# A change to a kernel

A Trainium2 kernel in Tile for eight cores. Each change is traced through the code before it is run; then its result is given, and at the end why.

## The inputs

From the reference program:

~~~python
kernel_name = 'mk_perceiver_d1_seqx_r2_0fbcc1'
~~~

The reference program's inputs, by name, type and shape, before any split over the cores:

~~~text
x: bfloat16 [1, 256, 512]
ctx_1024: bfloat16 [1, 25088, 512]
L0_xattn_Wk: bfloat16 [512, 512]
L0_xattn_Wv: bfloat16 [512, 512]
L0_xattn_bv: bfloat16 [512]
L0_xattn_Wq: bfloat16 [512, 512]
L0_xattn_bq: bfloat16 [512]
L0_xattn_Wo: bfloat16 [512, 512]
L0_xattn_bo: bfloat16 [512]
L0_attn_W1: bfloat16 [512, 512]
L0_attn_W2: bfloat16 [512, 512]
L0_attn_bias: bfloat16 [512]
L0_attn_embeddings_table: bfloat16 [21, 512]
L0_ffn_router_w: bfloat16 [8, 512]
L0_ffn_expert_bias: bfloat16 [8]
L0_ffn_w1: bfloat16 [8, 1024, 512]
L0_ffn_w3: bfloat16 [8, 1024, 512]
L0_ffn_w2: bfloat16 [8, 512, 1024]
L0_ffn_sw1: bfloat16 [2, 1024, 512]
L0_ffn_sw3: bfloat16 [2, 1024, 512]
L0_ffn_sw2: bfloat16 [2, 512, 1024]
~~~

## The kernel

This version passes the check below. Parts that the changes do not touch are left out, as marked.

~~~python
import numpy as np
from concourse import mybir
import concourse.bass as bass
from concourse.masks import make_identity
BF = mybir.dt.bfloat16
F = mybir.dt.float32
U = mybir.dt.uint32
I32 = mybir.dt.int32
AF = mybir.ActivationFunctionType
ALU = mybir.AluOpType
AX = mybir.AxisListType
ENG = mybir.EngineType
G8 = [list(range(8))]
EIGHT = ("core_a", "core_b", "hbm")
EPS = 1e-5
KEYS = 3136
SCALE = 512.0 ** -0.5
OP, STAGE = 0, 1
W = 36
def input_shard_spec():
    return {
        "ctx_1024": (None, EIGHT, None),
        "L0_xattn_Wo": (EIGHT, None),
        "L0_xattn_bo": (EIGHT,),
        "L0_ffn_w1": (None, EIGHT, None),
        "L0_ffn_w3": (None, EIGHT, None),
        "L0_ffn_w2": (None, None, EIGHT),
        "L0_ffn_sw1": (None, EIGHT, None),
        "L0_ffn_sw3": (None, EIGHT, None),
        "L0_ffn_sw2": (None, None, EIGHT),
    }
def _tables():
    t = np.zeros((8, 128, W + 256), np.float32)
    for r in range(8):
        t[r, :, 0:W] = (16 * r - 20 + np.arange(W) >= 0)[None, :]
        for f in range(64):
            d = 64 * r + f
            h, j, two = d // 256, (d % 256) // 2, d % 2
            t[r, j, W + (2 * h + two) * 64 + f] = 1.0
    return t
def kernel(tc, ins, outs):
    nc = tc.nc
    x = ins["x"]
    ctx = ins["ctx_1024"]
    out = outs[0]
    tab = nc.inline_tensor(_tables(), name="rank_tables")
    V, A, T, P_ = nc.vector, nc.scalar, nc.tensor, nc.gpsimd
    SY = mybir.DependencyInfo(mybir.DependencyClass.Sync, mybir.DependencyReason.DATA)
    def after(dma, on):
        tc.add_manual_dep(dma.ins, on.ins.name, SY, reason="keep the DMA queues short for an exchange")
    with (
        tc.sbuf_pool(name="c", bufs=1) as cp,
        tc.psum_pool(name="s", bufs=5) as ps,
        tc.psum_pool(name="o", bufs=2) as po,
        tc.psum_pool(name="m", bufs=1) as pm,
        tc.manual_schedule(),
    ):
        def sb(shape, dt, name, bufs=1):
            return cp.tile(shape, dt, name=name, bufs=bufs)
        def st():
            return ps.tile([128, 512], F, name="s")
        def mt():
            return pm.tile([128, 512], F, name="m")
        def bcopy(dst, src):
            V.tensor_scalar(dst.bitcast(U), src.bitcast(U), 0, None, op0=ALU.bitwise_or)
        def acopy(dst, src):
            A.copy(dst.bitcast(BF), src.bitcast(BF))
        def hcopy(dst, src):
            bcopy(dst[:, 0:256], src[:, 0:256])
            acopy(dst[:, 256:512], src[:, 256:512])
        wqs = ins["L0_xattn_Wq"][:, :].rearrange("(c p) d -> p c d", p=128)
        wq = [sb([128, 4, 256], BF, f"wq{h}") for h in range(2)]
        A.dma_start(out=wq[0][:], in_=wqs[:, :, 0:256])
        A.dma_start(out=wq[1][:, 0:2, :], in_=wqs[:, 0:2, 256:512])
        brow = sb([2, 512], BF, "brow")
        A.dma_start(out=brow[0:1, :], in_=ins["L0_xattn_bq"][:].unsqueeze(0))
        A.dma_start(out=wq[1][:, 2:4, :], in_=wqs[:, 2:4, 256:512])
        A.dma_start(out=brow[1:2, :], in_=ins["L0_xattn_bv"][:].unsqueeze(0))
        busy = sb([128, 512], BF, "busy")
        V.memset(busy[:], 1.0)
        warmup = [po.tile([128, 512], F, name="o")[:]]
        def keep_clock(n):
            for _ in range(n):
                T.matmul(warmup[0], lhsT=busy[:, 0:128], rhs=busy[:], start=True, stop=True)
        keep_clock(6)
        idb = sb([128, 128], BF, "idb")
        make_identity(nc, idb[:])
        idf = sb([128, 128], F, "idf")
        make_identity(nc, idf[:])
        mean_w = sb([128, 128], BF, "mean_w")
        V.memset(mean_w[:], 1.0 / 512.0)
        ones = sb([128, 128], F, "ones")
        V.memset(ones[:], 1.0)
        onesb = sb([128, 128], BF, "onesb")
        V.memset(onesb[:], 1.0)
        mhalf = sb([32, 1], F, "mhalf")
        V.memset(mhalf[:], -0.5)
        ebz = sb([128, 8], BF, "ebz")
        V.memset(ebz[:], 0.0)
        ct = sb([128, 512], BF, "ctxt")
        V.memset(ct[:], 0.0)
        bvb = sb([128, 4, 128], BF, "bvb")
        V.memset(bvb[:], 0.0)
        wo = sb([128, 512], BF, "wo")
        V.memset(wo[:], 0.0)
        bo = sb([128, 64], BF, "bo")
        V.memset(bo[:], 0.0)
        pr = sb([128, 2, 3328], BF, "pr")
        V.memset(pr[:, :, KEYS:], 0.0)
        warm = sb([1, 8], F, "warm")
        V.memset(warm[:], 1.0)
        A.activation(warm[:, 0:1], warm[:, 1:2], AF.Exp)
        iot = sb([128, 8], F, "iot")
        for e in range(8):
            P_.memset(iot[:, e : e + 1], float(e))
        pid = nc.sync.partition_id()
        xo = sb([32, 512], BF, "xo")
        nc.sync.dma_start(out=xo[:], in_=x[0, bass.ds(pid * 32, 32), :])
        cs = []
        def load_ctx(t):
            c = sb([128, 1024], BF, f"ctx{t}")
            cs.append(c)
            return nc.sync.dma_start(
                out=c[:], in_=ctx[0, 256 * t : 256 * t + 256, :].rearrange("(p two) d -> p (two d)", two=2)
            )
        load_ctx(0)
        wk = sb([128, 4, 512], BF, "wk")
        nc.sync.dma_start(out=wk[:], in_=ins["L0_xattn_Wk"][:, :].rearrange("(c p) d -> p c d", p=128))
        nc.sync.dma_start(out=ct[0:64, :], in_=ctx[0, 3072:3136, :])
        for t in range(1, 3):
            load_ctx(t)
        nc.sync.dma_start(out=wo[0:64, :], in_=ins["L0_xattn_Wo"][:, :])
        c3 = sb([128, 1024], BF, "ctx3")
        cs.append(c3)
        src3 = ctx[0, 768:1024, :].rearrange("(p two) d -> p two d", two=2)
        def load_half(two):
            return nc.sync.dma_start(out=c3[:, 512 * two : 512 * two + 512], in_=src3[:, two, :])
        load_half(0)
        cT, cP = {}, {}
        def ctx_transpose(t, halves=(0, 1)):
            if 0 in halves:
                if t % 2 == 0:
                    cT[t // 2] = sb([128, 2, 512], F, "k4", 8)
                cP[t] = st()
            dst = cT[t // 2][:, t % 2, :]
            pt = cP[t]
            for two in halves:
                for h in range(2):
                    o = (2 * h + two) * 128
                    T.transpose(
                        pt[:, o : o + 128], cs[t][:, two * 512 + 256 * h : two * 512 + 256 * h + 256].bitcast(F), idf[:]
                    )
            if 1 in halves:
                (bcopy if t % 2 else acopy)(dst, pt[:])
        stt = sb([32, 6], F, "stt")
        mv = sb([32, 2], F, "mv")
        V.bn_stats(stt[:], xo[:])
        V.bn_aggr(mv[:], stt[:])
        rs0 = sb([32, 1], F, "rs0")
        ve0 = sb([32, 1], F, "ve0")
        V.tensor_scalar(ve0[:], mv[:, 1:2], EPS, None, op0=ALU.add)
        P_.tensor_tensor(rs0[:], ve0[:], mhalf[:], op=ALU.pow)
        xn = sb([32, 512], BF, "xn")
        wqT = sb([128, 2, 512], F, "wqT")
        def wq_transpose(h, eng):
            pt = st()
            for c in range(4):
                T.transpose(pt[:, c * 128 : c * 128 + 128], wq[h][:, c, :].bitcast(F), idf[:])
            eng(wqT[:, h, :], pt[:])
        wq_transpose(0, acopy)
        pt = st()
        ptb = pt[:].bitcast(BF)
        for c in range(4):
            T.transpose(ptb[:, c * 2 : c * 2 + 2], brow[:, c * 128 : c * 128 + 128], idb[0:2, 0:2])
        bcol = sb([128, 4, 2], F, "bcol")
        A.copy(bcol[:], ptb[:, 0:8].rearrange("p (c k) -> p c k", k=2))
        V.tensor_scalar(xn[:], xo[:], mv[:, 0:1], rs0[:, 0:1], op0=ALU.subtract, op1=ALU.mult)
        wq_transpose(1, bcopy)
        wqTb = wqT[:].bitcast(BF).rearrange("p h (e two) -> p h e two", two=2)
        pt = st()
        ptb = pt[:].bitcast(BF)
        for ci in range(4):
            h, two = ci // 2, ci % 2
            T.transpose(ptb[:, ci * 32 : ci * 32 + 32], xn[:, 256 * h + two : 256 * h + 256 : 2], idb[0:32, 0:32])
        xnT = sb([128, 4, 32], BF, "xnT")
        A.copy(xnT[:], ptb[:, 0:128].rearrange("p (c t) -> p c t", c=4))
        ctx_transpose(0)
        pq = mt()
        for m in range(4):
            for ci in range(4):
                h, two = ci // 2, ci % 2
                T.matmul(
                    pq[:, m * 32 : m * 32 + 32],
                    lhsT=wqTb[:, h, m * 128 : m * 128 + 128, two],
                    rhs=xnT[:, ci, :],
                    start=(ci == 0),
                    stop=(ci == 3),
                )
        qpT = sb([128, 4, 32], BF, "qpT")
        V.tensor_tensor(
            qpT[:],
            pq[:, 0:128].rearrange("p (m t) -> p m t", m=4),
            bcol[:, 0:4, 0:1].to_broadcast([128, 4, 32]),
            op=ALU.add,
        )
        V.tensor_copy(bvb[:, :, 0], bcol[:, :, 1])
        keep_clock(1)
        pq2 = mt()
        for ci in range(4):
            h, two = ci // 2, ci % 2
            for m in range(4):
                T.matmul(
                    pq2[:, ci * 32 : ci * 32 + 32],
                    lhsT=wk[:, m, 256 * h + two : 256 * h + 256 : 2],
                    rhs=qpT[:, m, :],
                    start=(m == 0),
                    stop=(m == 3),
                )
        qk_own = sb([128, 32, 4], BF, "qk_own")
        qk_ready = V.tensor_scalar(
            qk_own[:].rearrange("p t c -> p c t"), pq2[:, 0:128].rearrange("p (c t) -> p c t", c=4), SCALE, None, op0=ALU.mult
        )
        ctT = sb([128, 2, 128], F, "ctT")
        pt = st()
        for h in range(2):
            T.transpose(pt[:, 128 * h : 128 * h + 128], ct[:, 256 * h : 256 * h + 256].bitcast(F), idf[:])
        acopy(ctT[:].rearrange("j h k -> j (h k)"), pt[:, 0:256])
        qk = sb([128, 8, 32, 4], BF, "qk")
        with tc.collective(replica_groups=G8, shared_outs=[qk[:]], sems=1) as cc:
            (r,) = cc.sems
            inc = cc.remote_dma_broadcast_einops(
                qk[:].rearrange("p r t c -> p r (t c)"), qk_own[:].rearrange("p t c -> p (t c)"), remote_sem=r,
                repeat="R p f -> S p R f",
            )
            cc.wait_inc(r, inc, acquire=[qk[:]])
        qkv = qk[:].rearrange("p r t c -> p (r t) c")
        after(load_half(1), qk_ready)
        for t in range(4, 12):
            load_ctx(t)
        xw = []
        for g in range(2):
            w = sb([W, 512], BF, f"xw{g}")
            if g == 0:
                nc.sync.dma_start(out=w[0:4, :], in_=x[0, bass.ds(((pid * 4 + 59) % 64) * 4, 4), :])
                nc.sync.dma_start(out=w[4:20, :], in_=x[0, bass.ds(((pid + 15) % 16) * 16, 16), :])
                nc.sync.dma_start(out=w[20:36, :], in_=x[0, bass.ds(pid * 16, 16), :])
            else:
                nc.sync.dma_start(out=w[:], in_=x[0, bass.ds(pid * 16 + 108, W), :])
            xw.append(w)
        ew = sb([30, 512], BF, "ew")
        nc.sync.dma_start(out=ew[0:21, :], in_=ins["L0_attn_embeddings_table"][:, :])
        nc.sync.dma_start(out=ew[21:22, :], in_=ins["L0_attn_bias"][:].unsqueeze(0))
        nc.sync.dma_start(out=ew[22:30, :], in_=ins["L0_ffn_router_w"][:, :])
        rt = sb([128, W + 256], F, "rt")
        nc.sync.dma_start(out=rt[:], in_=tab[bass.ds(pid, 1), :, :].rearrange("o p f -> p (o f)"))
        wv = sb([128, 4, 512], BF, "wv")
        nc.sync.dma_start(out=wv[:], in_=ins["L0_xattn_Wv"][:, :].rearrange("(c p) d -> p c d", p=128))
        nc.sync.dma_start(out=bo[0:1, :], in_=ins["L0_xattn_bo"][:].unsqueeze(0))
        nc.sync.dma_start(out=ebz[0:1, :], in_=ins["L0_ffn_expert_bias"][:].unsqueeze(0))
        UO = [4, 0, 1, 2, 3]
        w13n, w2n = {}, {}
        def load_moe(u):
            w = sb([128, 2, 2, 512], BF, f"w13_{u}")
            first = None
            for k, (nm_, snm) in enumerate((("L0_ffn_w1", "L0_ffn_sw1"), ("L0_ffn_w3", "L0_ffn_sw3"))):
                src = ins[snm][0:2, :, :] if u == 4 else ins[nm_][2 * u : 2 * u + 2, :, :]
                d = nc.sync.dma_start(out=w[:, k], in_=src.rearrange("e p d -> p e d"))
                first = first or d
            w13n[u] = w
            w = sb([128, 4, 2, 128], BF, f"w2_{u}")
            src = ins["L0_ffn_sw2"][0:2, :, :] if u == 4 else ins["L0_ffn_w2"][2 * u : 2 * u + 2, :, :]
            for e in range(2):
                nc.sync.dma_start(out=w[:, :, e, :], in_=src[e].rearrange("(p i) k -> p i k", i=4))
            w2n[u] = w
            return first
        load_moe(4)
        load_moe(0)
        wa = []
        def rows_transpose():
            pt = mt()
            ptb = pt[:].bitcast(BF)
            for ci in range(4):
                h, two = ci // 2, ci % 2
                T.transpose(ptb[:, ci * 32 : ci * 32 + 30], ew[:, 256 * h + two : 256 * h + 256 : 2], idb[0:30, 0:30])
            A.copy(ewT[:], ptb[:, 0:128].rearrange("p (c k) -> p c k", c=4)[:, :, 0:30])
        ewT = sb([128, 4, 30], BF, "ewT")
        rwT = ewT[:, :, 22:30]
# ... lines 288 to 290 left out
        ls = sb([128, 2, 8], F, "ls")
        def softmax_part(b, i, s_ap, k0, n, mid=None):
            if i == 0:
                V.tensor_reduce(nm[:, b, 0:1], s_ap, axis=AX.X, op=ALU.max, negate=True)
            else:
                V.tensor_reduce(cm[:, b, i : i + 1], s_ap, axis=AX.X, op=ALU.max, negate=True)
                V.tensor_tensor(nm[:, b, i : i + 1], nm[:, b, i - 1 : i], cm[:, b, i : i + 1], op=ALU.min)
            if mid:
                mid()
            A.activation(
                pr[:, b, k0 : k0 + n], s_ap, AF.Exp, bias=nm[:, b, i : i + 1], accum_out=ls[:, b, i : i + 1]
            )
        def scores(b, i, before=None, mid=None):
            s = st()
            for t in range(2):
                v = cT[i][:, t, :].bitcast(BF).rearrange("j (h two p d) -> j h p two d", h=2, two=2, d=2)
                for ci in range(4):
                    T.matmul(
                        s[:, t * 256 : t * 256 + 256].rearrange("q (p two) -> q p two", two=2),
                        lhsT=qkv[:, 128 * b : 128 * b + 128, ci],
                        rhs=v[:, ci // 2, :, :, ci % 2],
                        start=(ci == 0),
                        stop=(ci == 3),
                    )
            if before:
                before()
            softmax_part(b, i + 1, s[:], 512 * i, 512, mid)
        fs = sb([128, 2, 8], F, "fs")
        fl = sb([128, 2, 8], F, "fl")
        stat = [sb([128, 2], F, f"stat{b}") for b in range(2)]
        def factors(b):
            A.activation(fs[:, b, 0:7], nm[:, b, 0:7], AF.Exp, bias=nm[:, b, 6:7], scale=-1.0)
        def stats(b):
            V.tensor_copy(stat[b][:, 0:1], nm[:, b, 6:7])
            return V.scalar_tensor_tensor(
                fl[:, b, 0:7], fs[:, b, 0:7], 1.0, ls[:, b, 0:7], op0=ALU.mult, op1=ALU.mult,
                accum_out=stat[b][:, 1:2],
            )
        def rescale(b, eng, chunks=(1, 2, 3, 4, 5, 0)):
            for i in chunks:
                k0, n = (3072, 64) if i == 0 else (512 * (i - 1), 512)
                eng.tensor_scalar(pr[:, b, k0 : k0 + n], pr[:, b, k0 : k0 + n], fs[:, b, i : i + 1], None, op0=ALU.mult)
        ctx_transpose(1)
        ctx_transpose(2)
        pt = mt()
        ptb = pt[:].bitcast(BF)
        for m in range(4):
            T.transpose(ptb[:, m * 128 : m * 128 + 128], wo[:, m * 128 : m * 128 + 128], idb[:])
        woT = sb([128, 4, 64], BF, "woT")
        V.tensor_copy(woT[:], ptb[:, 0:512].rearrange("p (m o) -> p m o", m=4)[:, :, 0:64])
        ctx_transpose(3, (0,))
        s = st()
        v = ctT[:].bitcast(BF).rearrange("j h (k d) -> j h k d", d=2)
        for b in range(2):
            for ci in range(4):
                T.matmul(
                    s[:, b * 64 : b * 64 + 64],
                    lhsT=qkv[:, 128 * b : 128 * b + 128, ci],
                    rhs=v[:, ci // 2, 0:64, ci % 2],
                    start=(ci == 0),
                    stop=(ci == 3),
                )
        for b in range(2):
            softmax_part(b, 0, s[:, b * 64 : b * 64 + 64], 3072, 64)
        for i in range(5):
            scores(0, i, lambda: ctx_transpose(2 * i + 3, (0, 1) if i else (1,)), (lambda: ctx_transpose(2 * i + 4)) if i < 4 else rows_transpose)
        scores(0, 5, mid=lambda: factors(0))
        gbc = [None, None]
        gws = [None, None]
        def stats_exchange(b):
            alls = sb([128, 9, 2], F, f"alls{b}")
            with tc.collective(replica_groups=G8, shared_outs=[alls[:, 0:8]], sems=1) as cc:
                (r,) = cc.sems
                inc = cc.remote_dma_broadcast_einops(alls[:, 0:8], stat[b][:], remote_sem=r, repeat="R p f -> S p R f")
                cc.wait_inc(r, inc, acquire=[alls[:, 0:8]])
            return alls
        def stats_max(b, alls):
            gm = sb([128, 1], F, f"gm{b}")
            ge = sb([128, 9], F, f"ge{b}")
            V.tensor_copy(alls[:, 8, :], stat[b][:])
            V.tensor_reduce(gm[:], alls[:, 0:8, 0], axis=AX.X, op=ALU.min)
            A.activation(ge[:], alls[:, :, 0], AF.Exp, bias=gm[:], scale=-1.0)
            return ge
        def stats_global(b, alls, ge):
            gl = sb([128, 8], F, f"gl{b}")
            lt = sb([128, 1], F, f"lt{b}")
            gw = sb([128, 128], F, f"gw{b}")
            V.scalar_tensor_tensor(
                gl[:], ge[:, 0:8], 1.0, alls[:, 0:8, 1], op0=ALU.mult, op1=ALU.mult, accum_out=lt[:]
            )
            yield OP
            V.reciprocal(lt[:], lt[:])
            yield OP
# ... lines 384 to 386 left out
        def stats_spread(b):
            pg = mt()
            T.matmul(pg[:, 0:128], lhsT=gws[b][:], rhs=idf[:], start=True, stop=True)
            g = sb([128, 128], F, f"gbc{b}")
            V.tensor_copy(g[:], pg[:, 0:128])
            gbc[b] = g
# ... lines 393 to 395 left out
        def window_transpose():
            pt = st()
            ptb = pt[:].bitcast(BF).rearrange("p (g f) -> p g f", g=2)
            for g in range(2):
                for ci in range(4):
                    h, two = ci // 2, ci % 2
                    T.transpose(ptb[:, g, ci * W : ci * W + W], xw[g][:, 256 * h + two : 256 * h + 256 : 2], idb[0:W, 0:W])
            src = [ptb[:, g, 0 : 4 * W].rearrange("p (c t) -> p c t", c=4) for g in range(2)]
            yield
            A.copy(xwT[1][:], src[1])
            V.tensor_tensor(xwT[0][:], src[0], rt[:, 0:W].unsqueeze(1).to_broadcast([128, 4, W]), op=ALU.mult)
            yield
        OT = []
        for g in range(2):
            OT.append(sb([128, 148, 4], BF, f"OT{g}"))
        P_.memset(OT[0][:, 0:20, :], 0.0)
        prf = pr[:].bitcast(F)
        pTs, oo, ob = [{}, {}], [], []
        def p_transpose_part(b, g, eng):
            if g == 0:
                if b == 0:
                    o = po.tile([128, 512], F, name="o")
                    oo.append([o[:, 128 * c : 128 * c + 128] for c in range(4)])
                else:
                    o = [po.tile([128, 512], F, name="o") for _ in range(2)]
                    oo.append([o[c // 2][:, 128 * (c % 2) : 128 * (c % 2) + 128] for c in range(4)])
                ob.append(o)
            pt = st()
            if g == 3:
                pT = sb([128, 1, 128], BF, "pT3", 2)
                pTs[b][g] = pT[:].unsqueeze(3)
                T.transpose(pt[:, 0:64].bitcast(BF), pr[:, b, 3072:3200], idb[:])
                eng(pT[:].bitcast(F).rearrange("p t q -> p (t q)"), pt[:, 0:64])
                return
            pT = sb([128, 4, 128], F, f"pT{g}", 2)
            pTs[b][g] = (pT[:].bitcast(BF).rearrange("p t (q two) -> p t q two", two=2))
            for k in range(4):
                t = 4 * g + k
                T.transpose(pt[:, k * 128 : k * 128 + 128], prf[:, b, 128 * t : 128 * t + 128], idf[:])
            eng(pT[:].rearrange("p t q -> p (t q)"), pt[:])
        KG = [range(0, 4), range(4, 8), range(8, 12), range(12, 13)]
        def o_group(b, g, cs_=range(4)):
            for c in cs_:
                for t in KG[g]:
                    for two in range(2 if t < 12 else 1):
                        src = cs[t] if t < 12 else ct
                        T.matmul(
                            oo[b][c],
                            lhsT=src[:, two * 512 + 128 * c : two * 512 + 128 * c + 128],
                            rhs=pTs[b][g][:, t - KG[g][0], :, two],
                            start=(g == 0 and c in ((0,), (0, 2))[b] and t == 0 and two == 0), stop=(g == (3, 1)[b]),
                            skip_group_check=True,
                        )
        def o_evac(b, h=0):
            n = 2 if b else 4
            src = ob[1][h][:, 0:256] if b else ob[0][:]
            V.tensor_tensor(
                OT[b][:, 20:148, 2 * h : 2 * h + n].rearrange("p t c -> p c t"),
                src.rearrange("p (c t) -> p c t", c=n),
                gbc[b].unsqueeze(1).to_broadcast([128, n, 128]),
                op=ALU.mult,
            )
        w13T, w2T = {}, {}
        copier = [acopy]
        def fillers():
            for i, u in enumerate(UO):
                dst = sb([128, 2, 512], F, "k4", 8)
                for k in range(2):
                    pt = st()
                    for h in range(2):
                        for e in range(2):
                            o = (2 * h + e) * 128
                            T.transpose(pt[:, o : o + 128], w13n[u][:, k, e, 256 * h : 256 * h + 256].bitcast(F), idf[:])
                    copier[0](dst[:, k, :], pt[:])
                    if k == 1:
                        w13T[u] = dst[:].bitcast(BF).rearrange(
# ... lines 472 to 474 left out
                if i % 2 == 0:
                    w2t = sb([128, 2, 512], F, "k4", 8)
                pt = st()
                for k in range(4):
                    T.transpose(
                        pt[:, k * 128 : k * 128 + 128], w2n[u][:, k].rearrange("p e k -> p (e k)").bitcast(F), idf[:]
                    )
                copier[0](w2t[:, i % 2, :], pt[:])
                w2T[u] = w2t[:, i % 2, :].bitcast(BF).rearrange("k (d s) -> k d s", s=2)
                yield
        fill = fillers()
        def FA(n=1):
            copier[0] = acopy
            for _ in range(n):
                next(fill, None)
        pending = []
        def FD(n=1):
            copier[0] = lambda dst, src: pending.append((dst, src))
            for _ in range(n):
                next(fill, None)
        def flush(n=4):
            while pending and n:
                acopy(*pending.pop(0))
                n -= 1
        def FV(n=1):
            copier[0] = bcopy
            for _ in range(n):
                next(fill, None)
        rescale(0, V, (1, 2))
        stats(0)
        alls0 = stats_exchange(0)
        scores(1, 0)
        def first_group():
            p_transpose_part(0, 0, bcopy)
            rescale(0, V, (3, 4))
        scores(1, 1, first_group)
        rescale(0, P_, (5, 0))
        pw = mt()
        for c in range(4):
            for m in range(4):
# ... lines 515 to 518 left out
        for m in range(4):
            T.matmul(pw[:, 256:320], lhsT=bvb[:, m, :], rhs=woT[:, m, :], start=(m == 0), stop=False)
        T.matmul(pw[:, 256:320], lhsT=idb[:], rhs=bo[:], start=False, stop=True)
        vo_own = sb([128, 5, 64], BF, "vo_own")
        vo_ready = A.copy(vo_own[:], pw[:, 0:320].rearrange("p (c o) -> p c o", c=5))
        for nm_ in ("L0_attn_W1", "L0_attn_W2"):
            w = sb([128, 4, 512], BF, nm_)
            for h in range(2):
                d = nc.sync.dma_start(
                    out=w[:, 2 * h : 2 * h + 2, :],
                    in_=ins[nm_][256 * h : 256 * h + 256, :].rearrange("(j two) o -> j two o", two=2),
                )
                if not wa and h == 0:
                    after(d, vo_ready)
            wa.append(w)
        vo = sb([128, 5, 8, 64], BF, "vo")
        with tc.collective(replica_groups=G8, shared_outs=[vo[:]], sems=1) as cc:
            (r,) = cc.sems
            inc = cc.remote_dma_broadcast_einops(vo[:], vo_own[:], remote_sem=r, repeat="R p c o -> S p c R o")
            cc.wait_inc(r, inc, acquire=[vo[:]])
        vov = vo[:].rearrange("p c r o -> p c (r o)")
        P_.tensor_copy(rtb[:], rt[:])
        for k in range(20):
            P_.tensor_copy(etR[:, :, k : k + 1], ewT[:, :, 20 - k : 21 - k])
        window = window_transpose()
        next(window)
        o_group(0, 0, (0, 1))
        p_transpose_part(0, 1, bcopy)
        next(window)
        o_group(0, 0, (2, 3))
        p_transpose_part(0, 2, acopy)
        o_group(0, 1, (0, 1))
        p_transpose_part(0, 3, bcopy)
        o_group(0, 1, (2, 3))
        for _ in stats_global(0, alls0, stats_max(0, alls0)):
# ... lines 554 to 559 left out
        def squares(xa, n, tag):
            sq = sb([128, 4, 2, n], BF, f"sq{tag}")
            V.tensor_copy(sq[:, :, 0, :], xa)
            V.tensor_tensor(sq[:, :, 1, :], xa, xa, op=ALU.mult)
            return sq
        def moments(sq, n, pst):
            for ci in range(4):
                T.matmul(
                    pst[:, 0 : 2 * n], lhsT=mean_w[:], rhs=sq[:, ci].rearrange("p k t -> p (k t)"),
                    start=(ci == 0), stop=(ci == 3),
                )
            return pst
        def moment(sq, k, n, pst):
            for ci in range(4):
                T.matmul(
                    pst[:, k * n : k * n + n], lhsT=mean_w[:], rhs=sq[:, ci, k, :], start=(ci == 0), stop=(ci == 3)
                )
        def normalize(xa, sq, n, xnout, tag, pst):
            late = tag[1] == "1"
            if not late:
                moments(sq, n, pst)
            else:
                moment(sq, 0, n, pst)
            mm = sb([128, n], F, f"mm{tag}")
# ... lines 584 to 589 left out
            if late:
                pst = po.tile([128, 512], F, name="o")
                moment(sq, 1, n, pst)
            V.tensor_tensor(va[:], pst[:, n : 2 * n], va[:], op=ALU.subtract)
            (P_ if late else V).tensor_tensor(
                xc[:], xa, mm[:].unsqueeze(1).to_broadcast([128, 4, n]), op=ALU.subtract
            )
            yield OP
            V.tensor_scalar(va[:], va[:], 0.0, EPS, op0=ALU.max, op1=ALU.add)
            yield OP
            v = va[:]
# ... lines 601 to 603 left out
            z = sb([128, n], F, f"rs{tag}")
            V.tensor_scalar(y[:].bitcast(I32), v.bitcast(I32), -0.5, float(0x5F3759DF), op0=ALU.mult, op1=ALU.add)
            if late:
                xcy = sb([128, 4, n], F, f"xcy{tag}")
                P_.tensor_tensor(xcy[:], xc[:], y[:].unsqueeze(1).to_broadcast([128, 4, n]), op=ALU.mult)
            yield OP
            V.tensor_tensor(a[:], y[:], y[:], op=ALU.mult)
            yield OP
            if late:
                kk = 0.375 ** 0.5
                V.scalar_tensor_tensor(a[:], a[:], kk, v, op0=ALU.mult, op1=ALU.mult)
                yield OP
                V.scalar_tensor_tensor(q[:], a[:], -10.0 / 3.0 * kk, a[:], op0=ALU.add, op1=ALU.mult)
                yield OP
                V.scalar_tensor_tensor(
                    xnout, q[:].unsqueeze(1).to_broadcast([128, 4, n]), 1.875, xcy[:], op0=ALU.add, op1=ALU.mult
                )
                yield OP
                return
            V.tensor_tensor(a[:], a[:], v, op=ALU.mult)
            yield OP
            V.scalar_tensor_tensor(q[:], a[:], -10.0 / 3.0, a[:], op0=ALU.add, op1=ALU.mult)
            yield OP
            V.scalar_tensor_tensor(z[:], q[:], 5.0, y[:], op0=ALU.add, op1=ALU.mult)
            yield OP
            V.scalar_tensor_tensor(
                xnout, xc[:], 0.375, z[:].unsqueeze(1).to_broadcast([128, 4, n]), op0=ALU.mult, op1=ALU.mult
            )
            yield OP
        def run(g):
            while next(g, STAGE) != STAGE:
                pass
        def both(*gs):
            gs = list(gs)
            while gs:
                gs = [g for g in gs if next(g, STAGE) != STAGE]
        xgs = [None, None]
        def chain(g):
            Os = sb([128, W, 4], BF, f"Os{g}")
            otv = OT[g][:].rearrange("p t c -> p (t c)")
            win = bass.AP(otv.tensor, otv.offset, [list(otv.ap[0]), [64, 8], [1, 4 * W]])
            with tc.collective(replica_groups=G8, shared_outs=[Os[:]], shared_ins=[OT[g][:]], sems=1) as cc:
                (r,) = cc.sems
                inc = cc.remote_dma_broadcast_einops(
                    Os[:].rearrange("p t c -> p (t c)"), win, remote_sem=r, reduce="R p S f -> S p f", op=ALU.add
                )
                cc.wait_inc(r, inc, acquire=[Os[:]], acquire_for_writing=[OT[g][:]])
            yield STAGE
            mask = rtb[:, 0:W] if g == 0 else onesb[:, 0:W]
            px = st()
            for mi in range(4):
                h, two = mi // 2, mi % 2
# ... lines 656 to 660 left out
                T.matmul(
                    px[:, mi * W : mi * W + W], lhsT=vov[:, 4, 256 * h + two : 256 * h + 256 : 2], rhs=mask,
                    start=False, stop=True,
                )
            x1 = sb([128, 4, W], F, f"x1{g}")
# ... lines 666 to 685 left out
            def proj(w, wt, src):
                for mi in range(4):
                    h, two = mi // 2, mi % 2
                    for ci in range(4):
                        T.matmul(
                            p2[:, mi * 16 : mi * 16 + 16],
                            lhsT=wt[:, ci, 256 * h + two : 256 * h + 256 : 2],
                            rhs=src[:, ci, :],
                            start=(w == 0 and mi == 0 and ci == 0),
                            stop=(w == 1 and ci == 3),
                            skip_group_check=True,
                        )
# ... lines 698 to 709 left out
            with tc.collective(replica_groups=G8, shared_outs=[xg[:]], sems=1) as cc:
# ... lines 711 to 714 left out
                )
                cc.wait_inc(r, inc, acquire=[xg[:]])
            yield STAGE
        ys = [None, None]
# ... lines 719 to 753 left out
        def act_split(g, u, gts, sgs, cb, hh):
            for s2 in range(2):
                sc = sb([128, 128], BF, "scs", 2)
                V.tensor_tensor(sc[:], sgs[s2][:], cb[:, u, :], op=ALU.mult)
                yield OP
                V.tensor_tensor(hh[:, s2, :], gts[s2][:, 128:256], sc[:], op=ALU.mult)
                yield OP
# ... lines 761 to 774 left out
        def hidden():
            return sb([128, 2, 128], BF, "hh", 6)
        def down(g, u, hh, only=None):
            order = [(s2, n) for s2 in range(2) for n in range(2) if only in (None, s2)]
            if g == 1 and u == 3:
                order.sort(key=lambda sn: sn[1])
            for s2, n in order:
                    T.matmul(
                        ys[g][n], lhsT=hh[:, s2, :], rhs=w2T[u][:, ycut[g] * n : (512 if n else ycut[g]), s2],
                        start=(u == 4 and s2 == 0 and (n == 0 or g == 1)), stop=(u == 3 and s2 == 1),
                        skip_group_check=True,
                    )
        def finish_half(g, res):
# ... lines 788 to 793 left out
            if g == 0:
                ysum = sb([128, 64], BF, f"ysum{g}")
                with tc.collective(replica_groups=G8, shared_outs=[ysum[:]], shared_ins=[yb[:]], sems=1) as cc:
                    (r,) = cc.sems
                    inc = cc.remote_dma_broadcast_einops(
                        ysum[:], yb[:], remote_sem=r, reduce="R p (S f) -> S p f", op=ALU.add, sizes={"S": 8}
                    )
                    cc.wait_inc(r, inc, acquire=[ysum[:]], acquire_for_writing=[yb[:]])
                yield STAGE
                V.tensor_tensor(yo[:], ysum[:], res[:], op=ALU.add)
            else:
                ysl = sb([128, 8, 64], BF, "ysl")
                with tc.collective(replica_groups=G8, shared_outs=[ysl[:]], sems=1) as cc:
# ... lines 807 to 809 left out
                    )
                    cc.wait_inc(r, inc, acquire=[ysl[:]])
                warmup[0] = st()[:, 0:512]
                keep_clock(6)
# ... lines 814 to 817 left out
            with tc.collective(replica_groups=G8, shared_outs=[fin[:]], sems=1) as cc:
                (r,) = cc.sems
                inc = cc.remote_dma_broadcast_einops(fin[:], yo[:], remote_sem=r, repeat="R p f -> S p R f")
                cc.wait_inc(r, inc, acquire=[fin[:]])
            nc.sync.dma_start(out=out[0, 128 * g : 128 * g + 128, :], in_=fin[:].rearrange("p r f -> p (r f)"))
            yield STAGE
        class Moe:
            def __init__(self, g):
                self.g = g
                self.gate, self.h = {}, {}
            def router(self):
                g = self.g
                self.xv = xgs[g][:, 0].rearrange("p r t c -> p (r t) c")
                self.pl = mt()
                for ci in range(4):
                    T.matmul(self.pl[:, 0:8], lhsT=self.xv[:, :, ci], rhs=rwT[:, ci, :], start=(ci == 0), stop=False)
                T.matmul(self.pl[:, 0:8], lhsT=onesb[:], rhs=ebz[:], start=False, stop=True)
# ... lines 835 to 864 left out
            def spread(self):
                g = self.g
                pc = mt()
                for u in range(4):
                    T.matmul(
                        pc[:, u * 128 : u * 128 + 128],
                        lhsT=self.cwl[:, 2 * u : 2 * u + 2, :].rearrange("p e k -> p (e k)"), rhs=idb[:],
                        start=True, stop=True,
                    )
                self.cb = sb([128, 4, 128], BF, f"cb{g}")
                A.copy(self.cb[:], pc[:].rearrange("p (u t) -> p u t", u=4))
            def accumulator(self):
                g = self.g
                ya = po.tile([128, 512], F, name="o")
                ys[g] = [ya[:, 0:384], st()[:, 0:128]] if g else [ya[:, 0:256], ya[:, 256:512]]
            def up(self, u):
                self.gate[u] = up(self.g, u)
            def up_split(self, u):
                self.gate[u] = up_split(self.g, u)
            def act(self, u):
                self.h[u] = hidden()
                for _ in act(self.g, u, *self.gate[u], None if u == 4 else self.cb, self.h[u]):
                    pass
            def act_split(self, u):
                self.h[u] = hidden()
                for _ in act_split(self.g, u, *self.gate[u], self.cb, self.h[u]):
                    pass
            def down(self, u, only=None):
                down(self.g, u, self.h[u], only)
            def residual(self):
# ... lines 895 to 906 left out
            def finish(self):
                return finish_half(self.g, self.res)
        def step(g, n):
            for _ in range(n):
                next(g)
# ... lines 912 to 917 left out
        scores(1, 5, mid=lambda: factors(1))
# ... lines 919 to 1024 left out
~~~

## The check

Each version is built for the chip and then run in the instruction-level simulator with its race detector on. The run must end, and the outputs must be finite and agree with the reference within bounds. A version can fail by a data race, a semaphore race, a deadlock, NaN or inf, wrong values, a read of memory that it has not written, or a refusal by the build. The simulator fills memory that was never written with NaN and refuses most reads of bytes that still belong to an earlier tile. Tile gives a tile its slot at its first write; tiles of one tag take their slots in the order in which the code first writes them, while other ready work may be reordered; a deadlock over slots is found when the kernel is built. The race detector takes semaphore waits and drains, with what follows from them, as order. Queue order serves between TensorE's matmuls and transposes, except in the row-tile case below; on another engine it does not order a compute instruction's write after an earlier compute instruction's read, whatever the distance. It also counts as data races, when nothing orders them, two engines on one PSUM bank and 32-partition quadrant, reads included; two matmuls from different row tiles of one tiling mode into one bank and quadrant; and two Pool instructions in which different Q7 cores both read or both write the same 16 partitions, the cores being counted from each operand's start partition. A wait on an engine's compute instruction covers its earlier compute instructions. Most reads of SBUF or PSUM bytes last written under another tensor's name are refused, padding included.

## Change 1, to the kernel above

~~~diff
--- before.py
+++ after.py
@@ -20,6 +20,9 @@
 def input_shard_spec():
     return {
         "ctx_1024": (None, EIGHT, None),
+        "L0_xattn_Wq": (EIGHT, None),
+        "L0_xattn_Wk": (EIGHT, None),
+        "L0_xattn_bq": (EIGHT,),
         "L0_xattn_Wo": (EIGHT, None),
         "L0_xattn_bo": (EIGHT,),
         "L0_ffn_w1": (None, EIGHT, None),
@@ -68,13 +71,15 @@
         def hcopy(dst, src):
             bcopy(dst[:, 0:256], src[:, 0:256])
             acopy(dst[:, 256:512], src[:, 256:512])
-        wqs = ins["L0_xattn_Wq"][:, :].rearrange("(c p) d -> p c d", p=128)
-        wq = [sb([128, 4, 256], BF, f"wq{h}") for h in range(2)]
-        A.dma_start(out=wq[0][:], in_=wqs[:, :, 0:256])
-        A.dma_start(out=wq[1][:, 0:2, :], in_=wqs[:, 0:2, 256:512])
+        xf = sb([128, 2, 512], BF, "xf")
+        for a in range(2):
+            A.dma_start(out=xf[:, a, :], in_=x[0, 128 * a : 128 * a + 128, :])
+        wq = sb([64, 512], BF, "wq")
+        A.dma_start(out=wq[:], in_=ins["L0_xattn_Wq"][:, :])
+        wk = sb([64, 512], BF, "wk")
+        A.dma_start(out=wk[:], in_=ins["L0_xattn_Wk"][:, :])
         brow = sb([2, 512], BF, "brow")
-        A.dma_start(out=brow[0:1, :], in_=ins["L0_xattn_bq"][:].unsqueeze(0))
-        A.dma_start(out=wq[1][:, 2:4, :], in_=wqs[:, 2:4, 256:512])
+        A.dma_start(out=brow[0:1, 0:64], in_=ins["L0_xattn_bq"][:].unsqueeze(0))
         A.dma_start(out=brow[1:2, :], in_=ins["L0_xattn_bv"][:].unsqueeze(0))
         busy = sb([128, 512], BF, "busy")
         V.memset(busy[:], 1.0)
@@ -93,7 +98,7 @@
         V.memset(ones[:], 1.0)
         onesb = sb([128, 128], BF, "onesb")
         V.memset(onesb[:], 1.0)
-        mhalf = sb([32, 1], F, "mhalf")
+        mhalf = sb([128, 1], F, "mhalf")
         V.memset(mhalf[:], -0.5)
         ebz = sb([128, 8], BF, "ebz")
         V.memset(ebz[:], 0.0)
@@ -113,9 +118,6 @@
         iot = sb([128, 8], F, "iot")
         for e in range(8):
             P_.memset(iot[:, e : e + 1], float(e))
-        pid = nc.sync.partition_id()
-        xo = sb([32, 512], BF, "xo")
-        nc.sync.dma_start(out=xo[:], in_=x[0, bass.ds(pid * 32, 32), :])
         cs = []
         def load_ctx(t):
             c = sb([128, 1024], BF, f"ctx{t}")
@@ -124,18 +126,12 @@
                 out=c[:], in_=ctx[0, 256 * t : 256 * t + 256, :].rearrange("(p two) d -> p (two d)", two=2)
             )
         load_ctx(0)
-        wk = sb([128, 4, 512], BF, "wk")
-        nc.sync.dma_start(out=wk[:], in_=ins["L0_xattn_Wk"][:, :].rearrange("(c p) d -> p c d", p=128))
         nc.sync.dma_start(out=ct[0:64, :], in_=ctx[0, 3072:3136, :])
         for t in range(1, 3):
             load_ctx(t)
         nc.sync.dma_start(out=wo[0:64, :], in_=ins["L0_xattn_Wo"][:, :])
-        c3 = sb([128, 1024], BF, "ctx3")
-        cs.append(c3)
-        src3 = ctx[0, 768:1024, :].rearrange("(p two) d -> p two d", two=2)
-        def load_half(two):
-            return nc.sync.dma_start(out=c3[:, 512 * two : 512 * two + 512], in_=src3[:, two, :])
-        load_half(0)
+        for t in range(3, 6):
+            load_ctx(t)
         cT, cP = {}, {}
         def ctx_transpose(t, halves=(0, 1)):
             if 0 in halves:
@@ -152,74 +148,73 @@
                     )
             if 1 in halves:
                 (bcopy if t % 2 else acopy)(dst, pt[:])
-        stt = sb([32, 6], F, "stt")
-        mv = sb([32, 2], F, "mv")
-        V.bn_stats(stt[:], xo[:])
-        V.bn_aggr(mv[:], stt[:])
-        rs0 = sb([32, 1], F, "rs0")
-        ve0 = sb([32, 1], F, "ve0")
-        V.tensor_scalar(ve0[:], mv[:, 1:2], EPS, None, op0=ALU.add)
-        P_.tensor_tensor(rs0[:], ve0[:], mhalf[:], op=ALU.pow)
-        xn = sb([32, 512], BF, "xn")
-        wqT = sb([128, 2, 512], F, "wqT")
-        def wq_transpose(h, eng):
+        stt = sb([128, 2, 6], F, "stt")
+        mv = sb([128, 2, 2], F, "mv")
+        rs0 = sb([128, 2], F, "rs0")
+        ve0 = sb([128, 2], F, "ve0")
+        xn = sb([128, 2, 512], BF, "xn")
+        for a in range(2):
+            V.bn_stats(stt[:, a, :], xf[:, a, :])
+            V.bn_aggr(mv[:, a, :], stt[:, a, :])
+            V.tensor_scalar(ve0[:, a : a + 1], mv[:, a, 1:2], EPS, None, op0=ALU.add)
+            P_.tensor_tensor(rs0[:, a : a + 1], ve0[:, a : a + 1], mhalf[:], op=ALU.pow)
+        for a in range(2):
+            V.tensor_scalar(
+                xn[:, a, :], xf[:, a, :], mv[:, a, 0:1], rs0[:, a : a + 1], op0=ALU.subtract, op1=ALU.mult
+            )
+        pt = mt()
+        ptb = pt[:].bitcast(BF)
+        for ci in range(4):
+            h, two = ci // 2, ci % 2
+            T.transpose(ptb[:, ci * 64 : ci * 64 + 64], wq[:, 256 * h + two : 256 * h + 256 : 2], idb[0:64, 0:64])
+        wqT = sb([128, 4, 64], BF, "wqT")
+        A.copy(wqT[:].rearrange("p c m -> p (c m)"), ptb[:, 0:256])
+        ctx_transpose(0)
+        xnT = sb([128, 4, 2, 128], BF, "xnT")
+        for a in range(2):
             pt = st()
-            for c in range(4):
-                T.transpose(pt[:, c * 128 : c * 128 + 128], wq[h][:, c, :].bitcast(F), idf[:])
-            eng(wqT[:, h, :], pt[:])
-        wq_transpose(0, acopy)
-        pt = st()
+            ptb = pt[:].bitcast(BF)
+            for ci in range(4):
+                h, two = ci // 2, ci % 2
+                T.transpose(ptb[:, ci * 128 : ci * 128 + 128], xn[:, a, 256 * h + two : 256 * h + 256 : 2], idb[:])
+            (A.copy if a == 0 else V.tensor_copy)(xnT[:, :, a, :], ptb[:, 0:512].rearrange("p (c t) -> p c t", c=4))
+        pt = mt()
         ptb = pt[:].bitcast(BF)
         for c in range(4):
             T.transpose(ptb[:, c * 2 : c * 2 + 2], brow[:, c * 128 : c * 128 + 128], idb[0:2, 0:2])
         bcol = sb([128, 4, 2], F, "bcol")
         A.copy(bcol[:], ptb[:, 0:8].rearrange("p (c k) -> p c k", k=2))
-        V.tensor_scalar(xn[:], xo[:], mv[:, 0:1], rs0[:, 0:1], op0=ALU.subtract, op1=ALU.mult)
-        wq_transpose(1, bcopy)
-        wqTb = wqT[:].bitcast(BF).rearrange("p h (e two) -> p h e two", two=2)
-        pt = st()
-        ptb = pt[:].bitcast(BF)
+        pq = mt()
+        for ci in range(4):
+            T.matmul(
+                pq[0:64, 0:256], lhsT=wqT[:, ci, :], rhs=xnT[:, ci].rearrange("p a t -> p (a t)"),
+                start=(ci == 0), stop=(ci == 3),
+            )
+        qpT = sb([64, 256], BF, "qpT")
+        V.tensor_scalar(qpT[:], pq[0:64, 0:256], bcol[0:64, 0, 0:1], SCALE, op0=ALU.add, op1=ALU.mult)
+        ctx_transpose(1, (0,))
+        part = sb([128, 256, 4], BF, "part")
+        pk = [st(), st()]
         for ci in range(4):
             h, two = ci // 2, ci % 2
-            T.transpose(ptb[:, ci * 32 : ci * 32 + 32], xn[:, 256 * h + two : 256 * h + 256 : 2], idb[0:32, 0:32])
-        xnT = sb([128, 4, 32], BF, "xnT")
-        A.copy(xnT[:], ptb[:, 0:128].rearrange("p (c t) -> p c t", c=4))
-        ctx_transpose(0)
-        pq = mt()
-        for m in range(4):
-            for ci in range(4):
-                h, two = ci // 2, ci % 2
-                T.matmul(
-                    pq[:, m * 32 : m * 32 + 32],
-                    lhsT=wqTb[:, h, m * 128 : m * 128 + 128, two],
-                    rhs=xnT[:, ci, :],
-                    start=(ci == 0),
-                    stop=(ci == 3),
-                )
-        qpT = sb([128, 4, 32], BF, "qpT")
-        V.tensor_tensor(
-            qpT[:],
-            pq[:, 0:128].rearrange("p (m t) -> p m t", m=4),
-            bcol[:, 0:4, 0:1].to_broadcast([128, 4, 32]),
-            op=ALU.add,
+            T.matmul(
+                pk[h][:, two * 256 : two * 256 + 256], lhsT=wk[:, 256 * h + two : 256 * h + 256 : 2], rhs=qpT[:],
+                start=True, stop=True,
+            )
+        ctx_transpose(1, (1,))
+        V.tensor_copy(bvb[:, :, 0], bcol[:, :, 1])
+        A.copy(part[:, :, 0:2].rearrange("p t c -> p c t"), pk[0][:].rearrange("p (c t) -> p c t", c=2))
+        part_ready = V.tensor_copy(
+            part[:, :, 2:4].rearrange("p t c -> p c t"), pk[1][:].rearrange("p (c t) -> p c t", c=2)
         )
-        V.tensor_copy(bvb[:, :, 0], bcol[:, :, 1])
-        keep_clock(1)
-        pq2 = mt()
-        for ci in range(4):
-            h, two = ci // 2, ci % 2
-            for m in range(4):
-                T.matmul(
-                    pq2[:, ci * 32 : ci * 32 + 32],
-                    lhsT=wk[:, m, 256 * h + two : 256 * h + 256 : 2],
-                    rhs=qpT[:, m, :],
-                    start=(m == 0),
-                    stop=(m == 3),
-                )
-        qk_own = sb([128, 32, 4], BF, "qk_own")
-        qk_ready = V.tensor_scalar(
-            qk_own[:].rearrange("p t c -> p c t"), pq2[:, 0:128].rearrange("p (c t) -> p c t", c=4), SCALE, None, op0=ALU.mult
-        )
+        qk_own = sb([128, 128], BF, "qk_own")
+        with tc.collective(replica_groups=G8, shared_outs=[qk_own[:]], shared_ins=[part[:]], sems=1) as cc:
+            (r,) = cc.sems
+            inc = cc.remote_dma_broadcast_einops(
+                qk_own[:], part[:].rearrange("p t c -> p (t c)"), remote_sem=r, reduce="R p (S f) -> S p f", op=ALU.add,
+                sizes={"S": 8},
+            )
+            cc.wait_inc(r, inc, acquire=[qk_own[:]], acquire_for_writing=[part[:]])
         ctT = sb([128, 2, 128], F, "ctT")
         pt = st()
         for h in range(2):
@@ -229,14 +224,15 @@
         with tc.collective(replica_groups=G8, shared_outs=[qk[:]], sems=1) as cc:
             (r,) = cc.sems
             inc = cc.remote_dma_broadcast_einops(
-                qk[:].rearrange("p r t c -> p r (t c)"), qk_own[:].rearrange("p t c -> p (t c)"), remote_sem=r,
+                qk[:].rearrange("p r t c -> p r (t c)"), qk_own[:], remote_sem=r,
                 repeat="R p f -> S p R f",
             )
             cc.wait_inc(r, inc, acquire=[qk[:]])
         qkv = qk[:].rearrange("p r t c -> p (r t) c")
-        after(load_half(1), qk_ready)
-        for t in range(4, 12):
+        after(load_ctx(6), part_ready)
+        for t in range(7, 12):
             load_ctx(t)
+        pid = nc.sync.partition_id()
         xw = []
         for g in range(2):
             w = sb([W, 512], BF, f"xw{g}")
@@ -330,7 +326,6 @@
             for i in chunks:
                 k0, n = (3072, 64) if i == 0 else (512 * (i - 1), 512)
                 eng.tensor_scalar(pr[:, b, k0 : k0 + n], pr[:, b, k0 : k0 + n], fs[:, b, i : i + 1], None, op0=ALU.mult)
-        ctx_transpose(1)
         ctx_transpose(2)
         pt = mt()
         ptb = pt[:].bitcast(BF)
@@ -338,7 +333,9 @@
             T.transpose(ptb[:, m * 128 : m * 128 + 128], wo[:, m * 128 : m * 128 + 128], idb[:])
         woT = sb([128, 4, 64], BF, "woT")
         V.tensor_copy(woT[:], ptb[:, 0:512].rearrange("p (m o) -> p m o", m=4)[:, :, 0:64])
-        ctx_transpose(3, (0,))
+        ctx_transpose(3)
+        ctx_transpose(4)
+        ctx_transpose(5)
         s = st()
         v = ctT[:].bitcast(BF).rearrange("j h (k d) -> j h k d", d=2)
         for b in range(2):
@@ -353,7 +350,11 @@
         for b in range(2):
             softmax_part(b, 0, s[:, b * 64 : b * 64 + 64], 3072, 64)
         for i in range(5):
-            scores(0, i, lambda: ctx_transpose(2 * i + 3, (0, 1) if i else (1,)), (lambda: ctx_transpose(2 * i + 4)) if i < 4 else rows_transpose)
+            bt, mt_ = ([None, 7, 9, 11, None][i], [6, 8, 10, None, -1][i])
+            scores(
+                0, i, (lambda: ctx_transpose(bt)) if bt else None,
+                rows_transpose if mt_ == -1 else (lambda: ctx_transpose(mt_)) if mt_ else None,
+            )
         scores(0, 5, mid=lambda: factors(0))
         gbc = [None, None]
         gws = [None, None]
~~~

### Trace

1. The hunks in diff order.
 - Input spec: Wq and Wk become 64 × 512 per core, bq becomes 64 long.
 - ScalarE loads: `xf` [128,2,512], `wq` [64,512], `wk` [64,512], `brow[0:1, 0:64]`, `brow[1:2, :]`.
 - `mhalf` grows to [128,1]; `pid` moves down and `xo` goes.
 - Context loads: tiles 0 to 5 go early, 6 to 11 after; the half loads go.
 - Front block: layer norm of 256 rows, `wqT`, `xnT`, `bcol`, `pq`, `qpT`, `pk`, `part`, with tags "s" and "m".
 - Exchanges: a new reduce of `part` into `qk_own` [128,128], then the old broadcast into `qk`.
 - The order of `ctx_transpose` changes, and `bt`/`mt_` appear in the score loop.

2. Shapes of the sharded weights. Wq with `(EIGHT, None)` gives 512/8 = 64 rows, so `wq[:]` and `wk[:]` take 64 × 512 and match. bq gives 64 elements, which is the width of `brow[0:1, 0:64]`. The bv load stays 512 wide and replicated. These agree.

3. Who writes `brow`? It is `sb([2, 512], BF, "brow")` in a pool with bufs=1. Before the change, row 0 was filled with 512 elements of bq. Now row 0 receives columns 0 to 63 only, and row 1 receives all 512. No memset of `brow` is printed between its tile() call and its use; the memsets there name `busy`, `ct`, `bvb`, `wo`, `bo`, `pr` and others.

4. Who reads `brow`? The loop `T.transpose(ptb[:, c * 2 : c * 2 + 2], brow[:, c * 128 : c * 128 + 128], idb[0:2, 0:2])` runs for c = 0..3. At c = 0 it reads row 0, columns 0 to 127, of which 64 to 127 have no writer. At c = 1 it reads columns 128 to 255 and at c = 3 columns 384 to 511; row 0 has no writer there at all. So 448 elements of row 0, or 896 bytes, are read without ever having been written. No schedule changes that, because no instruction writes them.

5. Could the unwritten part stay harmless because only `bcol[0:64, 0, 0:1]` is used for bq? That use is clean. The read in step 4 still happens, and `A.copy(bcol[:], ptb[:, 0:8]...)` copies the column k = 0 for all four c and all 128 partitions, so the NaN fill is carried into `bcol`. The Trainium skill, on TensorE, gives the transpose as `out = in.T @ identity`. Taken as arithmetic, the bv column would be NaN × 0 + bv × 1, which is NaN as well, and would reach `bvb`. Taken as a move, the bv column survives, but the read of unwritten bytes remains.

6. The layer norm. `xf[:, a, :]` is written by two DMAs of 128 rows. `bn_stats` writes `stt[:, a, :]`, six values; `bn_aggr` writes two; `ve0` and `rs0` one column each. The Pool pow covers 128 partitions from partition 0 and reads SBUF only. All operands start at partition 0 and every byte has a writer.

7. The mt() tiles: one slot. In order these are the wq transposes, read by `A.copy(wqT...)`; the brow transposes, read by `A.copy(bcol...)`; then `pq`, read by the `qpT` op; later the `wo` transposes. Each is read before the next is first written, so the single slot turns over without a cycle.

8. The st() tiles: five slots. Context 0, two for `xnT`, one for context 1, two for `pk`, one for `ctT`. When `pk` is taken, context 1 (half done) and the pair hold three; the earlier three drain through copies that need no later tile. The fourth and fifth slots suffice.

9. Values of q and partial qk. `pq[0:64, 0:256]` sums four K = 128 matmuls, first with start. `qpT` is (pq + bq) × SCALE, with an fp32 pointer scalar and an immediate. `pk[h]` takes two single-matmul groups at columns 0 to 255 and 256 to 511. The second start clears bits of a bank whose first group is finished and leaves its data, as the Trainium skill states for PSUM. `pk[0]` goes to ScalarE and `pk[1]` to VectorE: separate banks, and disjoint bytes of `part`.

10. The reduce. `part` has 256 × 4 = 1024 elements per partition; S = 8 gives f = 128, or 32 tokens × 4, which equals `qk_own`. Core S gets tokens 32S to 32S+31, and the broadcast lays them out as r, t, c, so `qkv` keeps its order. The wait acquires `qk_own` before it is read as the source of the second exchange, and `part` for writing.

11. The score loop. Lambdas that use `bt` and `mt_` are called inside the same trip, so late binding does no harm. i = 0: mid 6. i = 1: before 7, mid 8. i = 2: 9 and 10. i = 3: 11. i = 4: `rows_transpose`. scores(0, 2) needs tiles 4 and 5, made before the loop; scores(0, 5) needs 10 and 11, made by i = 3. `k4` holds six context tiles out of eight slots.

12. Loads and order. `cs` is appended for t = 0, 1, 2, 3, 4, 5, 6, then 7 to 11, so the indices hold. `pid` is defined before `xw` uses it, and `xo` has no reader left. SBUF: the replaced weight tiles shrink by more than `xf`, `part`, `xn` and `xnT` grow.

13. Weighing. The exchange, the slots, the banks and the indices close. The brow read in step 4 has no closing line and is met on every schedule, early in the kernel. The forecast is a failure on the read of never-written bytes of `brow` row 0; NaN in `bcol` is the next sign of the same fault. The doubt is whether the check names it by the read or by the NaN, or lets an unused NaN by if the transpose only moves data.

Verdict before the run: it reads memory that it has not written, or goes out of bounds (chance of passing: 13 in 100).

### Result

The version produced NaN or inf.

~~~text
concourse.bass_interp.WorkerFailure: Worker process crashed during simulation: 1 (exit code 1), 2 (exit code 1), 3 (exit code 1), 4 (exit code 1), 5 (exit code 1), 6 (exit code 1), 7 (exit code 1), 8 (exit code 1)
Worker 1 raised bass_rust.NonfiniteError: m_225 has 448 nan elements, 43.75%
(The other workers' errors are in this exception's `raised`, and on stderr.)
~~~

## Trying a fix

Step 4 found this fault. The message's 448 nan elements are `brow[0:1, 64:512]`, and 448 of the 2 × 512 = 1024 elements of `brow` is its 43.75%; `m_225` is thus likely that tile's memory. A repair can write those columns before the transposes read them.

~~~diff
--- before.py
+++ after.py
@@ -80,4 +80,5 @@
         A.dma_start(out=wk[:], in_=ins["L0_xattn_Wk"][:, :])
         brow = sb([2, 512], BF, "brow")
+        V.memset(brow[0:1, 64:512], 0.0)
         A.dma_start(out=brow[0:1, 0:64], in_=ins["L0_xattn_bq"][:].unsqueeze(0))
         A.dma_start(out=brow[1:2, :], in_=ins["L0_xattn_bv"][:].unsqueeze(0))
~~~

The memset and the two loads now write all 1024 elements of `brow`, on disjoint bytes. Zeros reach only unused bq entries of `bcol`; bv stays intact. The memset starts at partition 0, takes no new space and no slot. What the NaN may have hidden is the new reduce followed by a push of `qk_own`, and the rounding of eight bf16 partial sums. Shapes, slots and order close there, so a pass is more likely. Chance of passing: 82 in 100.

The patched version passed the check.

The run confirms that writing the rest of `brow` row 0 is enough; it was not run on a chip. The patch cures the fault for the check and gives up no part of the change. The try calls `m_225` "likely that tile's memory"; `m` is the name of the `mt()` tiles, so it is the PSUM tile that `bcol` is copied from. Its 448 NaN elements are the transposed copies of `brow[0:1, 64:512]`, among the 128 × 8 = 1024 elements that `A.copy(bcol[:], ...)` reads; the try took them for the elements of `brow` itself, where the counts are the same.

## Why change 1 failed

The rule is the check's NaN fill, together with the message's test for nonfinite elements: a value may be unused later and still be refused when an instruction such as this `A.copy` reads it. Before the change, `brow[0:1, :]` took all 512 elements of bq, which protected the same transposes. No printed use needs the padding: `qpT` reads `bcol[0:64, 0, 0:1]`, and `bvb` reads `bcol[:, :, 1]`.

On a chip. Only the checker objects to this; by the code and the pages no harm to the result on a chip follows (not run).

The trace in hindsight. Steps 3 and 4 decided it. Step 13 has the cause but a wrong first sign: "failure on the read of never-written bytes", with "NaN in `bcol` is the next sign". The transposes' read of `brow` was not refused; the message names NaN in the PSUM tile that `bcol` is copied from.

Step 5 left open whether the transpose multiplies or moves. Multiplying would also make the bv column NaN, 896 of 1024 elements in all. The reported 448 settles it as a move in the simulator. The counts in steps 2, 9, 10 and 11 hold. The trace named no second fault, and the patched version showed none.

To carry over. When a load into a tile is narrowed, by sharding or otherwise, compare its new width with every later read of that tile, including transposes that carry unused columns, and either find a writer for the remainder or narrow every read that carries it, the copies out of PSUM included.
